# Gate-ranking scratch moved from SBUF into the ps_mid PSUM bank, and the GpSimd low-part subtraction split into quarter rows

A Trainium2 kernel in raw Bass, reviewed for correctness before it was run.

## The reference

~~~python
import numpy as np
import jax
import jax.numpy as jnp
def _softmax(x, axis=-1):
    return jax.nn.softmax(x, axis=axis)
def _gelu(x):
    return jax.nn.gelu(x, approximate=True)
def _silu(x):
    return jax.nn.silu(x)
def _sigmoid(x):
    return jax.nn.sigmoid(x)
def _layernorm(x, axis=-1, eps=1e-05):
    m = jnp.mean(x, axis=axis, keepdims=True)
    v = jnp.var(x, axis=axis, keepdims=True)
    return (x - m) / jnp.sqrt(v + eps)
def _scatter_add(tgt, idx, src, axis=0):
    return tgt.at[idx].add(src)
def _segment_sum(src, seg, n):
    return jax.ops.segment_sum(src, seg, n)
kernel_name = 'mk_flamingo_gated_d1_seqx_r2_70709e'
def setup_inputs(seed: int=0):
    np.random.seed(seed)
    _w = jnp.asarray
    def _rec_inputs():
        import jax
        import jax.numpy as jnp
        _rk = jax.random.key(seed)
        x = -0.000125 + 0.9999 * jax.random.normal(jax.random.fold_in(_rk, 1), (2, 1024, 2048), jnp.float32)
        _lenS = 1024 - jax.random.randint(jax.random.fold_in(_rk, 7), (2,), 0, max(1, 1024 // 4) + 1, jnp.int32)
        _lenS2 = 2048 - jax.random.randint(jax.random.fold_in(_rk, 8), (2,), 0, max(1, 2048 // 4) + 1, jnp.int32)
        _ctx_4096P = jax.random.normal(jax.random.fold_in(_rk, 11), (2, 16, 2048), jnp.float32)
        _ctx_4096c = jax.random.dirichlet(jax.random.fold_in(_rk, 511), 0.3 * jnp.ones((16,), jnp.float32), (2, 2048))
        _ctx_4096t = jnp.einsum('bsk,bkd->bsd', _ctx_4096c, _ctx_4096P)
        _ctx_4096t = _ctx_4096t * jax.lax.rsqrt(jnp.mean(jnp.square(_ctx_4096t)) + 1e-12) * 0.953939
        ctx_4096 = -5.72187e-05 + 0.999849 * (_ctx_4096t + 0.3 * jax.random.normal(jax.random.fold_in(_rk, 611), (2, 2048, 2048), jnp.float32))
        _g = jax.random.normal(jax.random.fold_in(_rk, 9001), (2, 1), jnp.float32)
        _g = jnp.sign(_g) * jnp.maximum(jnp.abs(_g), 1.0) + (_g == 0) * 1.0
        g_xattn = _g[0]
        g_ffn = _g[1]
        return (x, ctx_4096, g_xattn, g_ffn)
    x, ctx_4096, g_xattn, g_ffn = _rec_inputs()
    def _L0_xattn_setup():
        import jax, jax.numpy as jnp
        import numpy as np
        QMIN = 0.0
        QMAX = 255.0
        def fake_quant(x, scale, zp):
            s = scale.reshape(())
            z = zp.reshape(())
            q = jnp.clip(jnp.round(x / s + z), QMIN, QMAX)
            return (q - z) * s
        key = jax.random.key(seed)
        k1, k2 = jax.random.split(key)
        B, M, K, N = (4, 1024, 2048, 2048)
        x1 = jax.random.normal(k1, (B, M, K), dtype=jnp.float32)
        x2 = jax.random.normal(k2, (B, K, N), dtype=jnp.float32)
        x1_scale = jnp.full((1,), 8.0 / 255.0, dtype=jnp.float32)
        x1_zp = jnp.full((1,), 128.0, dtype=jnp.float32)
        x2_scale = jnp.full((1,), 8.0 / 255.0, dtype=jnp.float32)
        x2_zp = jnp.full((1,), 128.0, dtype=jnp.float32)
        return {'x1': x1, 'x2': x2, 'x1_scale': x1_scale, 'x1_zp': x1_zp, 'x2_scale': x2_scale, 'x2_zp': x2_zp}
    _L0_xattn_all = _L0_xattn_setup()
    _L0_xattn_in = {k: v for k, v in _L0_xattn_all.items() if k in ('x1_scale', 'x1_zp', 'x2_scale', 'x2_zp')}
    del _L0_xattn_all
    def _L0_ffn_setup():
        import jax, jax.numpy as jnp
        import numpy as np
        LORA_R = 16
        SCALE = 16.0 / np.sqrt(16.0)
        NUM_EXPERTS = 4
        TOP_K = 2
        IN_F = 2048
        OUT_F = 2048
        key = jax.random.key(seed)
        k_x, k_a, k_b, k_r = jax.random.split(key, 4)
        x = jax.random.normal(k_x, (2, 1024, IN_F), dtype=jnp.float32)
        A = jax.random.normal(k_a, (NUM_EXPERTS, LORA_R, IN_F), dtype=jnp.float32) * (1.0 / np.sqrt(IN_F))
        B = jax.random.normal(k_b, (NUM_EXPERTS, OUT_F, LORA_R), dtype=jnp.float32) * 0.02
        Wr = jax.random.normal(k_r, (NUM_EXPERTS, IN_F), dtype=jnp.float32) * 0.02
        return {'x': x, 'A': A, 'B': B, 'Wr': Wr}
    _L0_ffn_all = _L0_ffn_setup()
    _L0_ffn_in = {k: v for k, v in _L0_ffn_all.items() if k in ('A', 'B', 'Wr')}
    del _L0_ffn_all
    return {'x': x, 'ctx_4096': ctx_4096, 'g_xattn': g_xattn, 'g_ffn': g_ffn, 'L0_xattn_x1_scale': _L0_xattn_in['x1_scale'], 'L0_xattn_x1_zp': _L0_xattn_in['x1_zp'], 'L0_xattn_x2_scale': _L0_xattn_in['x2_scale'], 'L0_xattn_x2_zp': _L0_xattn_in['x2_zp'], 'L0_ffn_A': _L0_ffn_in['A'], 'L0_ffn_B': _L0_ffn_in['B'], 'L0_ffn_Wr': _L0_ffn_in['Wr']}
def reference(x, ctx_4096, g_xattn, g_ffn, L0_xattn_x1_scale, L0_xattn_x1_zp, L0_xattn_x2_scale, L0_xattn_x2_zp, L0_ffn_A, L0_ffn_B, L0_ffn_Wr):
    import jax
    import jax.numpy as jnp
    def _L0_xattn_ref(x1, x2, x1_scale, x1_zp, x2_scale, x2_zp):
        import jax, jax.numpy as jnp
        import numpy as np
        QMIN = 0.0
        QMAX = 255.0
        def fake_quant(x, scale, zp):
            s = scale.reshape(())
            z = zp.reshape(())
            q = jnp.clip(jnp.round(x / s + z), QMIN, QMAX)
            return (q - z) * s
        q1 = fake_quant(x1, x1_scale, x1_zp)
        q2 = fake_quant(x2, x2_scale, x2_zp)
        return jnp.matmul(q1, q2)
    def _L0_ffn_ref(x, A, B, Wr):
        import jax, jax.numpy as jnp
        import numpy as np
        LORA_R = 16
        SCALE = 16.0 / np.sqrt(16.0)
        NUM_EXPERTS = 4
        TOP_K = 2
        IN_F = 2048
        OUT_F = 2048
        orig_shape = x.shape
        flat = x.reshape(-1, orig_shape[-1])
        logits = flat @ Wr.T
        topk_vals, topk_idx = jax.lax.top_k(logits, TOP_K)
        T = flat.shape[0]
        neg_inf = jnp.finfo(logits.dtype).min
        sparse = jnp.full_like(logits, neg_inf)
        rows = jnp.arange(T)[:, None]
        sparse = sparse.at[rows, topk_idx].set(topk_vals)
        gates = jax.nn.softmax(sparse, axis=-1)
        mid = jnp.einsum('tf,erf->ter', flat, A)
        all_deltas = jnp.einsum('ter,eor->teo', mid, B) * SCALE
        delta = jnp.sum(gates[:, :, None] * all_deltas, axis=1)
        return delta.reshape(*orig_shape[:-1], -1)
    x = x + jnp.tanh(g_xattn[0]) * _L0_xattn_ref(_layernorm(x, axis=-1), ctx_4096, L0_xattn_x1_scale, L0_xattn_x1_zp, L0_xattn_x2_scale, L0_xattn_x2_zp)
    x = x + jnp.tanh(g_ffn[0]) * _L0_ffn_ref(_layernorm(x, axis=-1), L0_ffn_A, L0_ffn_B, L0_ffn_Wr)
    return x
_drawn_inputs = setup_inputs
def setup_inputs(seed=0):
    import zlib
    import numpy as np
    out = dict(_drawn_inputs(seed))
    spreads = {}
    factors = {'L0_ffn_A': 7.429, 'L0_ffn_B': 7.56, 'L0_ffn_Wr': 8.0}
    for name, (base, spread) in spreads.items():
        noise = np.random.default_rng([zlib.crc32(name.encode()), seed]).standard_normal(out[name].shape)
        drawn = base * np.exp(spread * noise) if base else spread * noise
        out[name] = jnp.asarray(drawn.astype(out[name].dtype))
    for name, factor in factors.items():
        out[name] = (out[name] * factor).astype(out[name].dtype)
    return out
~~~

## The kernel before

This version passed the check below.

Parts that the change does not touch are left out, as marked.

~~~python
from contextlib import ExitStack
import concourse.bass as bass
import concourse.mybir as mybir
ALU = mybir.AluOpType
ACT = mybir.ActivationFunctionType
AX = mybir.AxisListType
F32 = mybir.dt.float32
F32R = mybir.dt.float32r
BF16 = mybir.dt.bfloat16
F16 = mybir.dt.float16
I32 = mybir.dt.int32
U8 = mybir.dt.uint8
P = 128
BANK = 512
HALF = 1024
ROUND = 1.5 * 2.0 ** 23
QMAX = 255.0
EPS = 1e-5
BYTE_BASE = 1024.0
LORA_SCALE = 4.0
E, R = 4, 16
ER = E * R
J = ER + E
RING = 5
FIRST = 4
STEADY = 9
UNITS = 17
EXPONENT = 0x7F800000
TWICE_BIAS = float(0x7F000000)
def build(nc, x, ctx_in, params, lora_a, lora_b, out):
    B, M, D = x.shape
    K, N = ctx_in.shape[1:]
    KT, NB = K // P, N // BANK
    TILES = B * M // P
    PER_B = M // P
    LAST = TILES - 1
    HK = HALF // P
    assert (D, N, KT, NB, 2 * ER) == (2 * HALF, D, 16, 4, P)
    x_rows = x.rearrange("b m d -> (b m) d")
    out_rows = out.rearrange("b m d -> (b m) d")
    ctx_pairs = ctx_in.rearrange("b (j p two) n -> (b j) two p n", p=P, two=2)
    with ExitStack() as stack:
        def sb(name, shape, dt):
            return stack.enter_context(nc.sbuf_tensor(name, shape, dt))
        def sem(name):
            return stack.enter_context(nc.semaphore(name))
# ... lines 47 to 57 left out
        ident_f = sb("ident_f", [P, P], F32)
        scales = sb("scales", [P, 2, J], F32)
        mids = sb("mids", [P, J], F32)
        gated = sb("gated", [P, 2, ER], F32)
        gT_hi = sb("gT_hi", [P, P], F32R)
        gT_lo = sb("gT_lo", [P, P], F32R)
        rest_part = sb("rest_part", [P, 3, 2], BF16)
        rest_any = sb("rest_any", [P, 1], I32)
        SMALL = 340
# ... lines 67 to 80 left out
        par = small(6)
        inv_s = small(2)
        centre = small(2)
        neg_centre = small(2)
        low_centre = small(1)
        rest = small(2)
        rest_tmp = small(2)
        rest_flag = small(2)
        gates_raw = small(2)
        gain = small(2)
        half_neg = small(1)
        x_stats = small(NB, 6)
        x_mv = small(2)
        x_var = small(1)
        x_rstd = small(1)
        q_scale = small(2)
        q_neg = small(1)
        h_stats = small(2, NB, 6)
        h_mv = small(2, 2)
        h_var = small(1)
        h_rstd = small(2)
        h_bias = small(2)
        before = small(E, E)
        beats = small(E, 2, E)
        rank = small(E)
        neg_top = small(1)
        expd = small(E)
        kept = small(E, R)
        kept_sum = small(1)
        kept_inv = small(1)
        a_amax = small(J)
        a_max = small(1)
        a_pow = small(1)
        a_inv = small(1)
        def bank(name):
            return stack.enter_context(nc.psum_tensor(name, [P, BANK], F32))
        h_hi, h_lo = h_parts[:, 0, :], h_parts[:, 1, :]
        ps_main = [bank("ps_main0"), bank("ps_main1")]
        ps_turn = [bank("ps_turn0"), bank("ps_turn1")]
        ps_mid = bank("ps_mid")
        ps_gate = bank("ps_gate")
        ps_delta = [bank("ps_delta0"), bank("ps_delta1")]
        first_banks = [ps_turn, [ps_mid, ps_gate], ps_delta, ps_main]
        def product_bank(b, n):
            return first_banks[b][n % 2] if b < FIRST else ps_main[n % 2]
        def parts_done(b, n):
            if b >= FIRST:
                return NB * b + n + 1
            return 2 * b + n + 1 + (2 * FIRST - 2 if n >= 2 else 0)
        def place(i):
            return (0, i % KT, i // KT) if i < 2 * KT else (1, (i - 2 * KT) // 2, i % 2)
        late_unit = (8, 9, 10, 11, 12, 13, 14, 15, 16, 13, 14, 15, 14, 15, 15, 16)
        unit_of = [i % KT for i in range(3 * KT)] + list(late_unit)
        def unit_turn(i):
            had = [j for j in range(i) if unit_of[j] == unit_of[i]]
            return (had[-1] if had else None), len(had)
        par_loaded, a_loaded, b_loaded = sem("par_loaded"), sem("a_loaded"), sem("b_loaded")
        x_loaded = [[sem(f"x_loaded{r}{h}") for h in range(2)] for r in range(RING)]
        row_loaded = [sem(f"row_loaded{s}") for s in range(UNITS)]
        out_stored = [sem(f"out_stored{r}") for r in range(RING)]
        ident_zero, ident_ready, masks_ready = sem("ident_zero"), sem("ident_ready"), sem("masks_ready")
        par_step, consts_ready, tanh_done = sem("par_step"), sem("consts_ready"), sem("tanh_done")
        a_turned, a_step, a_scale_ready = sem("a_turned"), sem("a_step"), sem("a_scale_ready")
        a_part_step, a_ready, b_step, b_ready = sem("a_part_step"), sem("a_ready"), sem("b_step"), sem("b_ready")
        row_scaled, row_coded = sem("row_scaled"), sem("row_coded")
        x_stats_done, x_mv_ready, x_var_ready, x_rstd_ready = sem("x_stats_done"), sem("x_mv_ready"), sem("x_var_ready"), sem("x_rstd_ready")
# ... lines 147 to 149 left out
        h_stats_done, h_mv_ready, h_var_ready, h_rstd_ready = sem("h_stats_done"), sem("h_mv_ready"), sem("h_var_ready"), sem("h_rstd_ready")
        h_bias_ready, h2_ready, h_hi_ready, h_lo_ready = sem("h_bias_ready"), sem("h2_ready"), sem("h_hi_ready"), sem("h_lo_ready")
        hi_turned, hiT_ready = sem("hi_turned"), sem("hiT_ready")
        lo_turned, loT_ready = sem("lo_turned"), [sem("loT_ready0"), sem("loT_ready1")]
        hi_used, lo_used, mids_read, mids_scaled = sem("hi_used"), sem("lo_used"), sem("mids_read"), sem("mids_scaled")
        gate_step, top_ready, exp_done = sem("gate_step"), sem("top_ready"), sem("exp_done")
        gated_ready, gate_turned, gT_step, gT_ready = sem("gated_ready"), sem("gate_turned"), sem("gT_step"), sem("gT_ready")
        dve_waited, base_ready = sem("dve_waited"), sem("base_ready")
        delta_done, out_ready = sem("delta_done"), sem("out_ready")
        block = stack.enter_context(nc.Block())
        def wait(eng, s, value):
            if value > 0:
                eng.wait_ge(s, value)
        def batch(b):
            return b // PER_B
        def cols(n):
            return slice(n * BANK, (n + 1) * BANK)
        def half(h):
            return slice(h * HALF, (h + 1) * HALF)
        def as16(ps, dt):
            return ps[:, :].bitcast(dt)
# ... lines 171 to 177 left out
        spare_unit = q1T[:, 3, :, :].rearrange("p k m -> p (k m)").bitcast(F32)
        work = [work0[:, :], q1T[:, 1, :, :].rearrange("p k m -> p (k m)").bitcast(F32)]
        c_byte = c_code[:, :, :].rearrange("p s n -> p (s n)").bitcast(U8).rearrange("p (s n two) -> p s n two", s=2, two=2)[:, :, :, 0]
        x_pair = x_byte[:, :].bitcast(F16)
# ... lines 182 to 186 left out
        def _(sp):
            def load_x(b, h):
                if b == RING - 1:
                    sp.wait_ge(a_ready, 1)
                wait(sp, out_stored[b % RING], 32 * (b // RING))
                sp.dma_start(xr[:, b % RING, half(h)], x_rows[bass.ts(b, P), half(h)]).then_inc(x_loaded[b % RING][h], 16)
            def load_row(i):
                batch_of, k, h = place(i)
# ... lines 195 to 197 left out
                elif unit_of[i] == UNITS - 1:
                    sp.wait_ge(main_done, parts_done(3, 3))
                sp.dma_start(stage(i), ctx_pairs[(KT * batch_of + k) // 2, k % 2, :, half(h)]).then_inc(row_loaded[unit_of[i]], 16)
            def load_a():
                sp.dma_start(a_raw, lora_a).then_inc(a_loaded, 16)
            def load_b():
                sp.dma_start(b_raw, lora_b).then_inc(b_loaded, 16)
            def store(b, h):
                sp.wait_ge(out_ready, NB * b + 2 * h + 2)
                sp.dma_start(out_rows[bass.ts(b, P), half(h)], xr[:, b % RING, half(h)]).then_inc(out_stored[b % RING], 16)
            sp.dma_start(par[:, :], params.unsqueeze(0).to_broadcast([P, 6])).then_inc(par_loaded, 16)
            load_x(0, 0)
            load_x(0, 1)
# ... lines 211 to 287 left out
            for r in range(RING):
                sp.wait_ge(out_stored[r], 32 * len(range(r, TILES, RING)) + (32 if r == LAST % RING else 0))
        @block.gpsimd
        def _(pool):
            nc.gpsimd.memset(c_code[:, :, :], BYTE_BASE).then_inc(base_ready, 1)
            nc.gpsimd.memset(half_neg[:, :], -0.5).then_inc(masks_ready, 1)
            nc.gpsimd.memset(ident_h[:, :], 0.0).then_inc(ident_zero, 1)
            nc.gpsimd.memset(ident_f[:, :], 0.0).then_inc(ident_zero, 1)
            nc.gpsimd.memset(before[:, :, :], 1.0).then_inc(ident_zero, 1)
            pool.wait_ge(ident_zero, 3)
            for m in (ident_h, ident_f):
                nc.gpsimd.affine_select(out=m[:, :], in_=m[:, :], compare_op=ALU.not_equal, fill=1.0, base=0,
                                        pattern=[[-1, P]], channel_multiplier=1).then_inc(ident_ready, 1)
            nc.gpsimd.affine_select(out=before[:, :, :], in_=before[:, :, :], compare_op=ALU.is_gt, fill=0.0, base=0,
                                    pattern=[[1, E], [-1, E]], channel_multiplier=0).then_inc(masks_ready, 1)
            pool.wait_ge(masks_ready, 2)
            def power_x(b):
                pool.wait_ge(x_var_ready, b + 1)
                nc.gpsimd.tensor_tensor(x_rstd[:, :], x_var[:, :], half_neg[:, :], ALU.pow).then_inc(x_rstd_ready, 1)
            def power_h(b):
                pool.wait_ge(h_var_ready, b + 1)
                wait(pool, h2_ready, 2 * (b - 1))
                nc.gpsimd.tensor_tensor(h_rstd[:, b % 2:b % 2 + 1], h_var[:, :], half_neg[:, :], ALU.pow).then_inc(h_rstd_ready, 1)
            def low_part(b, h):
                pool.wait_ge(h2_ready, 2 * b + h + 1)
                pool.wait_ge(h_hi_ready, b + 1)
                wait(pool, lo_turned, 2 * (b - 1) + h + 1)
                nc.gpsimd.tensor_tensor(h_lo[:, half(h)], work[h], h_hi[:, half(h)], ALU.subtract).then_inc(h_lo_ready, 1)
            def split_a():
                a_view = a_raw.rearrange("p (k j) -> p k j", j=J)
                pool.wait_ge(a_loaded, 16)
                pool.wait_ge(a_scale_ready, 1)
                nc.gpsimd.tensor_tensor(a_view, a_view, scales[:, 1, :].unsqueeze(1).to_broadcast([P, KT, J]), ALU.mult).then_inc(a_part_step, 1)
                pool.wait_ge(a_part_step, 1)
                nc.gpsimd.tensor_copy(a_parts[:, :, 0, :], a_view).then_inc(a_part_step, 1)
                pool.wait_ge(a_part_step, 2)
                nc.gpsimd.tensor_tensor(a_parts[:, :, 1, :], a_view, a_parts[:, :, 0, :], ALU.subtract).then_inc(a_ready, 1)
            for b in range(0, 4):
                power_x(b)
            split_a()
            power_x(4)
            power_h(0)
            for b in range(1, 4):
                power_h(b)
                low_part(b - 1, 0)
                low_part(b - 1, 1)
            low_part(3, 0)
            low_part(3, 1)
            power_x(5)
            for b in range(6, 8):
                power_h(b - 2)
# ... lines 339 to 357 left out
        def _(act):
            act.wait_ge(par_loaded, 16)
            nc.scalar.activation(gates_raw[:, :], par[:, 4:6], ACT.Tanh).then_inc(tanh_done, 1)
            act.wait_ge(consts_ready, 1)
            act.wait_ge(base_ready, 1)
            def scale_row(i):
                act.wait_ge(row_loaded[unit_of[i]], 16 * (unit_turn(i)[1] + 1))
                wait(act, row_coded, i - 1)
                nc.scalar.activation(c_byte[:, i % 2, :], stage(i), ACT.Identity,
                                     bias=par[:, 3:4], scale=inv_s[:, 1:2]).then_inc(row_scaled, 1)
            def scale_x(b):
                act.wait_ge(q_scale_ready, b + 1)
                wait(act, q1_turned, b)
                nc.scalar.activation(x_byte[:, :], xr[:, b % RING, :], ACT.Identity,
                                     bias=q_scale[:, 1:2], scale=q_scale[:, 0:1]).then_inc(x_scaled, 1)
            def copy_q1T(b):
                act.wait_ge(q1_turned, b + 1)
                if b >= FIRST:
                    last_user = {FIRST: 0, FIRST + 1: 2}.get(b, b - 2)
                    act.wait_ge(main_done, parts_done(last_user, NB - 1))
                nc.scalar.activation(q1T_of(b).rearrange("p (j two) m -> p j two m", two=2),
                                     as16(turn_bank(b), U8).rearrange("p (j m two) -> p j two m", m=P, two=2),
                                     ACT.Identity, bias=neg_centre[:, 0:1], scale=1.0).then_inc(q1T_ready, 1)
            def high_part(b):
                act.wait_ge(h_bias_ready, b + 1)
                wait(act, hi_turned, 2 * b)
                wait(act, h_lo_ready, 2 * b)
                if b == 0:
                    act.wait_ge(b_ready, 1)
                nc.scalar.activation(h_hi[:, :], xr[:, b % RING, :], ACT.Identity,
                                     bias=h_bias[:, b % 2:b % 2 + 1], scale=h_rstd[:, b % 2:b % 2 + 1]).then_inc(h_hi_ready, 1)
            def normal_half(b, h):
                if b == 0 and h == 1:
                    act.wait_ge(main_done, parts_done(1, NB - 1))
                nc.scalar.activation(work[h], xr[:, b % RING, half(h)], ACT.Identity,
                                     bias=h_bias[:, b % 2:b % 2 + 1], scale=h_rstd[:, b % 2:b % 2 + 1]).then_inc(h2_ready, 1)
            def copy_hiT(b, h):
                act.wait_ge(hi_turned, 2 * b + h + 1)
                wait(act, lo_used, 2 * (b - 1) + h + 1)
                nc.scalar.copy(hT[:, h, :, :], as16(ps_turn[h], F16).rearrange("p (k m) -> p k m", m=P)).then_inc(hiT_ready, 1)
            def copy_loT(b):
                act.wait_ge(lo_turned, 2 * b + 1)
                act.wait_ge(hi_used, 2 * b + 1)
                nc.scalar.copy(hT[:, 0, :, :], as16(ps_turn[0], F16).rearrange("p (k m) -> p k m", m=P)).then_inc(loT_ready[0], 1)
            def gate_exp(b):
                act.wait_ge(top_ready, b + 1)
                nc.scalar.activation(expd[:, :], mids[:, ER:J], ACT.Exp, bias=neg_top[:, :], scale=1.0).then_inc(exp_done, 1)
            scale_row(0)
            scale_row(1)
            scale_x(0)
# ... lines 408 to 536 left out
        def _(pe):
# ... lines 538 to 540 left out
            def turn_q1(b, gates):
# ... lines 542 to 544 left out
                if b > FIRST:
                    wait_q1T(pe, b - 1)
                wait(pe, gT_ready, gates)
                for j in range(HK):
                    mm = pe.transpose(as16(turn_bank(b), F16)[:, j * P:(j + 1) * P], x_pair[:, j * P:(j + 1) * P], ident_h[:, :])
                mm.then_inc(q1_turned, 1)
            def rests(b, n, acc):
                r1 = [rest_part[:, c, 0:1].to_broadcast([P, P]) for c in range(3)]
                r2 = [rest_part[:, c, 1:2].to_broadcast([P, BANK]) for c in range(3)]
                with pe.Fori(0, KT) as k:
                    for c in range(3):
# ... lines 556 to 572 left out
                        pe.wait_ge(a_scale_ready, 1)
                for k in range(first, end):
                    pe.wait_ge(row_coded, h * KT + k + 1)
                    for n in (2 * h, 2 * h + 1):
                        product(b, n, k, general)
            def main(b, n, general, first=0, end=KT):
                if first == 0:
                    pe.wait_ge(x1_ready, parts_done(b, n - 2) if n >= 2 else parts_done(b - 1, n + 2))
                    if n == 0:
                        wait_q1T(pe, b)
                for k in range(first, end):
                    if b == PER_B and n % 2 == 0:
                        pe.wait_ge(row_coded, 2 * KT + 2 * k + n // 2 + 1)
                    product(b, n, k, general)
            def turn_hi(b, h):
                pe.wait_ge(h_hi_ready, b + 1)
                if b == 0:
                    pe.wait_ge(x1_ready, parts_done(0, 2 + h))
                wait(pe, loT_ready[h], b)
                for k in range(HK):
                    mm = pe.transpose(as16(ps_turn[h], F16)[:, k * P:(k + 1) * P], h_hi[:, (h * HK + k) * P:(h * HK + k + 1) * P], ident_h[:, :])
                mm.then_inc(hi_turned, 1)
            def turn_lo(b, h):
                pe.wait_ge(h_lo_ready, 2 * b + h + 1)
                pe.wait_ge(hiT_ready, 2 * b + h + 1)
                for k in range(HK):
                    mm = pe.transpose(as16(ps_turn[h], F16)[:, k * P:(k + 1) * P], h_lo[:, (h * HK + k) * P:(h * HK + k + 1) * P], ident_h[:, :])
                mm.then_inc(lo_turned, 1)
            def mid_hi(b, h):
                pe.wait_ge(hiT_ready, 2 * b + h + 1)
                if h == 0:
                    wait(pe, mids_read, b)
                    if b == 0:
                        pe.wait_ge(x1_ready, parts_done(1, 2))
                        pe.wait_ge(a_ready, 1)
                for k in range(HK):
                    kk = h * HK + k
                    mm = pe.matmul(ps_mid[:, 0:2 * J], hT[:, h, k, :], a_parts[:, kk, :, :].rearrange("p c j -> p (c j)"),
                                   start=(kk == 0), stop=False)
                mm.then_inc(hi_used, 1)
            def mid_lo(b, h):
                pe.wait_ge(loT_ready[h], b + 1)
                for k in range(HK):
                    kk = h * HK + k
                    mm = pe.matmul(ps_mid[:, J:2 * J], hT[:, h, k, :], a_parts[:, kk, 0, :], start=False, stop=(kk == KT - 1))
                mm.then_inc(lo_used, 1)
            def turn_gate(b, q1):
# ... lines 620 to 622 left out
                if q1 > FIRST:
                    wait_q1T(pe, q1 - 1)
                wait(pe, gT_ready, b)
                pe.transpose(ps_gate[:, 0:P], gated[:, :, :].rearrange("p d j -> p (d j)"), ident_f[:, :]).then_inc(gate_turned, 1)
            def delta(b, n):
                pe.wait_ge(gT_step, b + 1)
                if b == 0 and n < 2:
                    pe.wait_ge(x1_ready, parts_done(2, 2 + n))
                    pe.wait_ge(b_ready, 1)
                wait(pe, out_ready, NB * b + n - 1)
                pe.matmul(ps_delta[n % 2][:, :], gT_hi[:, :], lora_bT[:, cols(n)], start=True, stop=False)
                pe.wait_ge(gT_ready, b + 1)
# ... lines 635 to 651 left out
            def spread_scales():
                pe.wait_ge(a_step, 4)
                pe.matmul(ps_main[1][:, P:P + J], a_pow[0:J, :].to_broadcast([J, P]), ident_f[0:J, 0:J], start=True, stop=True)
                pe.matmul(ps_main[1][:, P + J:P + 2 * J], a_inv[0:J, :].to_broadcast([J, P]), ident_f[0:J, 0:J], start=True,
                          stop=True).then_inc(a_turned, 1)
            def program(general):
# ... lines 658 to 957 left out
        GATE_STEPS = 7
        @block.vector
        def _(dve):
            def parameters():
# ... lines 962 to 964 left out
                dve.wait_ge(par_step, 2)
                nc.vector.tensor_scalar(centre[:, :], centre[:, :], ROUND, -ROUND, ALU.add, ALU.add).then_inc(par_step, 1)
                dve.wait_ge(par_step, 3)
                nc.vector.tensor_scalar(neg_centre[:, :], centre[:, :], -1.0, None, ALU.mult).then_inc(par_step, 1)
                nc.vector.tensor_scalar(low_centre[:, :], centre[:, 1:2], -1.0, -BYTE_BASE, ALU.mult, ALU.add).then_inc(par_step, 1)
                dve.wait_ge(par_step, 5)
                dve.sem_inc(consts_ready, 1)
            def rests_of_points():
                nc.vector.tensor_tensor(rest[:, :], centre[:, :], par[:, 2:4], ALU.subtract).then_inc(par_step, 1)
                dve.wait_ge(par_step, 6)
                nc.vector.tensor_copy(rest_part[:, 0, :], rest[:, :]).then_inc(par_step, 1)
                nc.vector.tensor_scalar(rest_flag[:, :], rest[:, :], 0.0, None, ALU.not_equal).then_inc(par_step, 1)
                dve.wait_ge(par_step, 8)
                nc.vector.tensor_tensor(rest_tmp[:, :], rest[:, :], rest_part[:, 0, :], ALU.subtract).then_inc(par_step, 1)
                nc.vector.tensor_reduce(rest_any[:, :], rest_flag[:, :], AX.X, ALU.max).then_inc(par_step, 1)
                dve.wait_ge(par_step, 10)
                nc.vector.tensor_copy(rest_part[:, 1, :], rest_tmp[:, :]).then_inc(par_step, 1)
                dve.wait_ge(par_step, 11)
                nc.vector.tensor_tensor(rest_part[:, 2, :], rest_tmp[:, :], rest_part[:, 1, :], ALU.subtract).then_inc(par_step, 1)
                dve.wait_ge(tanh_done, 1)
                nc.vector.tensor_scalar(gain[:, 0:1], gates_raw[:, 0:1], par[:, 0:1], par[:, 1:2], ALU.mult, ALU.mult).then_inc(par_step, 1)
                nc.vector.tensor_scalar(gain[:, 1:2], gates_raw[:, 1:2], LORA_SCALE, None, ALU.mult).then_inc(par_step, 1)
                dve.wait_ge(par_step, 14)
                dve.sem_inc(consts_ready, 1)
            def code_row(i):
                batch_of, k, h = place(i)
                dve.wait_ge(row_scaled, i + 1)
                nc.vector.tensor_scalar(q2[:, batch_of, k, half(h)], c_code[:, i % 2, :], low_centre[:, :], None, ALU.add).then_inc(row_coded, 1)
            def stats_x(b, h):
                dve.wait_ge(x_loaded[b % RING][h], 16 * (b // RING + 1))
                for n in (2 * h, 2 * h + 1):
                    nc.vector.bn_stats(x_stats[:, n, :], xr[:, b % RING, cols(n)]).then_inc(x_stats_done, 1)
            def var_x(b):
# ... lines 998 to 1000 left out
                dve.wait_ge(x_mv_ready, b + 1)
                nc.vector.tensor_scalar(x_var[:, :], x_mv[:, 1:2], EPS, None, ALU.add).then_inc(x_var_ready, 1)
            def scale_of_x(b):
                dve.wait_ge(x_rstd_ready, b + 1)
                wait(dve, x_scaled, b)
                nc.vector.tensor_scalar(q_scale[:, 0:1], x_rstd[:, :], inv_s[:, 0:1], None, ALU.mult).then_inc(q_step, 1)
                nc.vector.tensor_scalar(q_neg[:, :], x_rstd[:, :], inv_s[:, 0:1], -1.0, ALU.mult, ALU.mult).then_inc(q_step, 1)
                dve.wait_ge(q_step, 2 * b + 2)
                nc.vector.tensor_scalar(q_scale[:, 1:2], x_mv[:, 0:1], q_neg[:, :], par[:, 2:3], ALU.mult, ALU.add).then_inc(q_scale_ready, 1)
            def copy_q1T(b):
                dve.wait_ge(q1_turned, b + 1)
                nc.vector.tensor_scalar(q1T_of(b).rearrange("p (j two) m -> p j two m", two=2),
                                        as16(turn_bank(b), U8).rearrange("p (j m two) -> p j two m", m=P, two=2),
                                        neg_centre[:, 0:1], None, ALU.add).then_inc(q1T_first, 1)
            def largest_of_a():
                dve.wait_ge(a_loaded, 16)
                nc.vector.tensor_reduce(a_amax[:, :], a_raw.rearrange("p (k j) -> p j k", j=J), AX.X, ALU.max,
                                        apply_absolute_value=True).then_inc(a_step, 1)
            def powers_of_a():
                dve.wait_ge(a_turned, 1)
                nc.vector.tensor_reduce(a_max[0:J, :], ps_main[1][0:J, 0:P], AX.X, ALU.max).then_inc(a_step, 1)
                dve.wait_ge(a_step, 2)
                nc.vector.tensor_scalar(a_pow[0:J, :].bitcast(I32), a_max[0:J, :].bitcast(I32), EXPONENT, None, ALU.bitwise_and).then_inc(a_step, 1)
                dve.wait_ge(a_step, 3)
                nc.vector.tensor_scalar(a_inv[0:J, :].bitcast(I32), a_pow[0:J, :].bitcast(I32), -1.0, TWICE_BIAS,
                                        ALU.mult, ALU.add).then_inc(a_step, 1)
            def copy_scales():
                dve.wait_ge(a_turned, 2)
                nc.vector.tensor_copy(scales[:, :, :].rearrange("p s j -> p (s j)"), ps_main[1][:, P:P + 2 * J]).then_inc(a_scale_ready, 1)
            def high_of_b():
                dve.wait_ge(b_loaded, 16)
                nc.vector.tensor_scalar(lora_bT[:, :], b_raw, gain[:, 1:2], None, ALU.mult).then_inc(b_step, 1)
            def low_of_b():
                dve.wait_ge(b_step, 1)
                nc.vector.scalar_tensor_tensor(out=lora_bT[ER:P, :], in0=b_raw[ER:P, :], scalar=gain[ER:P, 1:2],
                                               in1=lora_bT[ER:P, :].bitcast(F32), op0=ALU.mult, op1=ALU.subtract).then_inc(b_ready, 1)
            def add_main(b, n):
                dve.wait_ge(main_done, parts_done(b, n))
                x1 = xr[:, b % RING, cols(n)]
                nc.vector.scalar_tensor_tensor(out=x1, in0=product_bank(b, n)[:, :], scalar=gain[:, 0:1], in1=x1,
                                               op0=ALU.mult, op1=ALU.add).then_inc(x1_ready, 1)
            def stats_h(b, n):
                dve.wait_ge(x1_ready, parts_done(b, n))
                nc.vector.bn_stats(h_stats[:, b % 2, n, :], xr[:, b % RING, cols(n)]).then_inc(h_stats_done, 1)
            def var_h(b):
                dve.wait_ge(h_stats_done, NB * (b + 1))
                dve.sem_inc(dve_waited, 1)
                nc.vector.bn_aggr(h_mv[:, b % 2, :], h_stats[:, b % 2, :, :].rearrange("p n s -> p (n s)")).then_inc(h_mv_ready, 1)
                dve.wait_ge(h_mv_ready, b + 1)
                wait(dve, h_rstd_ready, b)
                nc.vector.tensor_scalar(h_var[:, :], h_mv[:, b % 2, 1:2], EPS, None, ALU.add).then_inc(h_var_ready, 1)
            def bias_h(b):
                dve.wait_ge(h_rstd_ready, b + 1)
                nc.vector.tensor_scalar(h_bias[:, b % 2:b % 2 + 1], h_mv[:, b % 2, 0:1], h_rstd[:, b % 2:b % 2 + 1], -1.0,
                                        ALU.mult, ALU.mult).then_inc(h_bias_ready, 1)
            def copy_loT(b):
                dve.wait_ge(lo_turned, 2 * b + 2)
                dve.wait_ge(hi_used, 2 * b + 2)
                nc.vector.tensor_copy(hT[:, 1, :, :], as16(ps_turn[1], F16).rearrange("p (k m) -> p k m", m=P)).then_inc(loT_ready[1], 1)
            def step(b, n):
                dve.wait_ge(gate_step, GATE_STEPS * b + n)
            def rank_gates(b):
                dve.wait_ge(lo_used, 2 * b + 2)
                nc.vector.tensor_reduce(mids[:, :], ps_mid[:, 0:2 * J].rearrange("p (c j) -> p j c", j=J), AX.X, ALU.add).then_inc(mids_read, 1)
                dve.wait_ge(mids_read, b + 1)
                nc.vector.tensor_tensor(mids[:, :], mids[:, :], scales[:, 0, :], ALU.mult).then_inc(mids_scaled, 1)
                dve.wait_ge(mids_scaled, b + 1)
                logits = mids[:, ER:J]
                each = logits.unsqueeze(1).to_broadcast([P, E, E])
                own = logits.unsqueeze(2).to_broadcast([P, E, E])
                nc.vector.tensor_reduce(neg_top[:, :], logits, AX.X, ALU.max, negate=True).then_inc(top_ready, 1)
                nc.vector.tensor_tensor(beats[:, :, 0, :], each, own, ALU.is_gt).then_inc(gate_step, 1)
                nc.vector.tensor_tensor(beats[:, :, 1, :], each, own, ALU.is_equal).then_inc(gate_step, 1)
                step(b, 2)
                nc.vector.tensor_tensor(beats[:, :, 1, :], beats[:, :, 1, :], before[:, :, :], ALU.mult).then_inc(gate_step, 1)
                step(b, 3)
                nc.vector.tensor_reduce(rank[:, :], beats[:, :, :, :].rearrange("p e c j -> p e (c j)"), AX.X, ALU.add).then_inc(gate_step, 1)
            def weigh(b):
                step(b, 4)
                dve.wait_ge(exp_done, b + 1)
                nc.vector.scalar_tensor_tensor(out=kept[:, :, :], in0=rank[:, :].unsqueeze(2).to_broadcast([P, E, R]), scalar=1.5,
                                               in1=expd[:, :].unsqueeze(2).to_broadcast([P, E, R]),
                                               op0=ALU.is_lt, op1=ALU.mult).then_inc(gate_step, 1)
                step(b, 5)
                nc.vector.tensor_reduce(kept_sum[:, :], kept[:, :, 0], AX.X, ALU.add).then_inc(gate_step, 1)
                step(b, 6)
                nc.vector.reciprocal(kept_inv[:, :], kept_sum[:, :]).then_inc(gate_step, 1)
                step(b, 7)
                nc.vector.scalar_tensor_tensor(out=gated[:, :, :], in0=mids[:, 0:ER].unsqueeze(1).to_broadcast([P, 2, ER]),
                                               scalar=kept_inv[:, :],
                                               in1=kept[:, :, :].rearrange("p e r -> p (e r)").unsqueeze(1).to_broadcast([P, 2, ER]),
                                               op0=ALU.mult, op1=ALU.mult).then_inc(gated_ready, 1)
            def split_gate(b):
                dve.wait_ge(gate_turned, b + 1)
                wait(dve, delta_done, NB * b)
                nc.vector.tensor_copy(gT_hi[:, :], ps_gate[:, 0:P]).then_inc(gT_step, 1)
                dve.wait_ge(gT_step, b + 1)
                nc.vector.tensor_tensor(gT_lo[:, :], ps_gate[:, 0:P], gT_hi[:, :].bitcast(F32), ALU.subtract).then_inc(gT_ready, 1)
            def add_delta(b, n):
                dve.wait_ge(delta_done, NB * b + n + 1)
                x1 = xr[:, b % RING, cols(n)]
                src = ps_main[n - 2] if b == LAST and n >= 2 else ps_delta[n % 2]
                nc.vector.tensor_tensor(x1, src[:, :], x1, ALU.add).then_inc(out_ready, 1)
            parameters()
            stats_x(0, 0)
# ... lines 1106 to 1371 left out
                add_main(b, 0)
                stats_h(b, 0)
                add_delta(b - 2, 2)
                add_delta(b - 2, 3)
                if b < LAST:
                    stats_x(b + 1, 1)
                    var_x(b + 1)
                add_main(b, 1)
                stats_h(b, 1)
                if b < LAST:
                    scale_of_x(b + 1)
                copy_loT(b - 1)
                add_main(b, 2)
                rank_gates(b - 1)
                stats_h(b, 2)
                weigh(b - 1)
            split_gate(LAST - 1)
            add_main(LAST, 3)
            stats_h(LAST, 3)
            var_h(LAST)
            add_delta(LAST - 1, 0)
            bias_h(LAST)
            dve.wait_ge(h_bias_ready, TILES)
            dve.wait_ge(h_lo_ready, 2 * LAST)
            for h in range(2):
                nc.vector.tensor_scalar(work[h], xr[:, LAST % RING, half(h)], h_rstd[:, LAST % 2:LAST % 2 + 1],
                                        h_bias[:, LAST % 2:LAST % 2 + 1], ALU.mult, ALU.add).then_inc(h2_ready, 1)
            dve.wait_ge(h2_ready, 2 * TILES)
            dve.wait_ge(lo_turned, 2 * LAST)
            dve.wait_ge(h_hi_ready, TILES)
            for h in range(2):
                nc.vector.tensor_tensor(h_lo[:, half(h)], work[h], h_hi[:, half(h)], ALU.subtract).then_inc(h_lo_ready, 1)
            for n in range(1, NB):
                add_delta(LAST - 1, n)
            copy_loT(LAST)
            rank_gates(LAST)
            weigh(LAST)
            split_gate(LAST)
            for n in range(NB):
                add_delta(LAST, n)
def kernel(**inputs):
    import numpy as np
    import concourse.bacc as bacc
    from concourse.bass_utils import run_bass_kernel_spmd
    params = np.concatenate([np.asarray(inputs[n]).reshape(1) for n in (
        "L0_xattn_x1_scale", "L0_xattn_x2_scale", "L0_xattn_x1_zp", "L0_xattn_x2_zp", "g_xattn", "g_ffn")])
    a = np.asarray(inputs["L0_ffn_A"])
    b = np.asarray(inputs["L0_ffn_B"])
    a_rows = np.concatenate([a.reshape(ER, -1), np.asarray(inputs["L0_ffn_Wr"])], axis=0)
    a_cols = a_rows.T.reshape(-1, P, J).transpose(1, 0, 2).reshape(P, -1)
    b_cols = b.transpose(0, 2, 1).reshape(ER, -1)
    arrays, args = {}, []
    nc = bacc.Bacc("TRN2", target_bir_lowering=False, num_devices=1, dynamic_dma_scratch_size=128)
    for name, value in (("x", inputs["x"]), ("ctx_4096", inputs["ctx_4096"]), ("params", params), ("A", a_cols),
                        ("B", np.concatenate([b_cols, b_cols], axis=0))):
        value = np.ascontiguousarray(value)
        arrays[f"in_{name}"] = value
        args.append(nc.dram_tensor(f"in_{name}", value.shape, mybir.dt.from_np(value.dtype), kind="ExternalInput").ap())
    out = nc.dram_tensor("out_x", inputs["x"].shape, F32, kind="ExternalOutput").ap()
# ... lines 1431 to 1434 left out
~~~

## The change

The change keeps VectorE and GpSimd out of each other's way on their shared SBUF port. The small gate operations work in spare columns of `ps_mid`, so they take one operand from PSUM and one from SBUF; a second copy of the logits, `logits_too`, serves the comparisons. GpSimd's `low_part` now runs as two 512-column instructions per half, so each one holds the port for less time. The `h_lo_ready` and `mids_scaled` counts are rescaled to match.

~~~diff
--- before.py
+++ after.py
@@ -100,13 +100,10 @@
         h_var = small(1)
         h_rstd = small(2)
         h_bias = small(2)
         before = small(E, E)
-        beats = small(E, 2, E)
-        rank = small(E)
         neg_top = small(1)
         expd = small(E)
-        kept = small(E, R)
         kept_sum = small(1)
         kept_inv = small(1)
         a_amax = small(J)
         a_max = small(1)
@@ -119,8 +116,14 @@
         ps_turn = [bank("ps_turn0"), bank("ps_turn1")]
         ps_mid = bank("ps_mid")
         ps_gate = bank("ps_gate")
         ps_delta = [bank("ps_delta0"), bank("ps_delta1")]
+        after = [3 * J, 3 * J + E, 3 * J + E + 2 * E * E, 3 * J + 2 * E + 2 * E * E, 3 * J + 2 * E + 2 * E * E + ER]
+        mids_sum = ps_mid[:, 2 * J:3 * J]
+        logits_too = ps_mid[:, after[0]:after[1]]
+        beats = ps_mid[:, after[1]:after[2]].rearrange("p (a b c) -> p a b c", b=2, c=E)
+        rank = ps_mid[:, after[2]:after[3]]
+        kept = ps_mid[:, after[3]:after[4]].rearrange("p (e r) -> p e r", r=R)
         first_banks = [ps_turn, [ps_mid, ps_gate], ps_delta, ps_main]
         def product_bank(b, n):
             return first_banks[b][n % 2] if b < FIRST else ps_main[n % 2]
         def parts_done(b, n):
@@ -311,9 +314,12 @@
             def low_part(b, h):
                 pool.wait_ge(h2_ready, 2 * b + h + 1)
                 pool.wait_ge(h_hi_ready, b + 1)
                 wait(pool, lo_turned, 2 * (b - 1) + h + 1)
-                nc.gpsimd.tensor_tensor(h_lo[:, half(h)], work[h], h_hi[:, half(h)], ALU.subtract).then_inc(h_lo_ready, 1)
+                for c in range(2):
+                    part = slice(c * BANK, (c + 1) * BANK)
+                    nc.gpsimd.tensor_tensor(h_lo[:, half(h)][:, part], work[h][:, part], h_hi[:, half(h)][:, part],
+                                            ALU.subtract).then_inc(h_lo_ready, 1)
             def split_a():
                 a_view = a_raw.rearrange("p (k j) -> p k j", j=J)
                 pool.wait_ge(a_loaded, 16)
                 pool.wait_ge(a_scale_ready, 1)
@@ -380,9 +386,9 @@
                                      ACT.Identity, bias=neg_centre[:, 0:1], scale=1.0).then_inc(q1T_ready, 1)
             def high_part(b):
                 act.wait_ge(h_bias_ready, b + 1)
                 wait(act, hi_turned, 2 * b)
-                wait(act, h_lo_ready, 2 * b)
+                wait(act, h_lo_ready, 4 * b)
                 if b == 0:
                     act.wait_ge(b_ready, 1)
                 nc.scalar.activation(h_hi[:, :], xr[:, b % RING, :], ACT.Identity,
                                      bias=h_bias[:, b % 2:b % 2 + 1], scale=h_rstd[:, b % 2:b % 2 + 1]).then_inc(h_hi_ready, 1)
@@ -592,9 +598,9 @@
                 for k in range(HK):
                     mm = pe.transpose(as16(ps_turn[h], F16)[:, k * P:(k + 1) * P], h_hi[:, (h * HK + k) * P:(h * HK + k + 1) * P], ident_h[:, :])
                 mm.then_inc(hi_turned, 1)
             def turn_lo(b, h):
-                pe.wait_ge(h_lo_ready, 2 * b + h + 1)
+                pe.wait_ge(h_lo_ready, 4 * b + 2 * h + 2)
                 pe.wait_ge(hiT_ready, 2 * b + h + 1)
                 for k in range(HK):
                     mm = pe.transpose(as16(ps_turn[h], F16)[:, k * P:(k + 1) * P], h_lo[:, (h * HK + k) * P:(h * HK + k + 1) * P], ident_h[:, :])
                 mm.then_inc(lo_turned, 1)
@@ -1060,26 +1066,27 @@
             def step(b, n):
                 dve.wait_ge(gate_step, GATE_STEPS * b + n)
             def rank_gates(b):
                 dve.wait_ge(lo_used, 2 * b + 2)
-                nc.vector.tensor_reduce(mids[:, :], ps_mid[:, 0:2 * J].rearrange("p (c j) -> p j c", j=J), AX.X, ALU.add).then_inc(mids_read, 1)
+                nc.vector.tensor_reduce(mids_sum, ps_mid[:, 0:2 * J].rearrange("p (c j) -> p j c", j=J), AX.X, ALU.add).then_inc(mids_read, 1)
                 dve.wait_ge(mids_read, b + 1)
-                nc.vector.tensor_tensor(mids[:, :], mids[:, :], scales[:, 0, :], ALU.mult).then_inc(mids_scaled, 1)
-                dve.wait_ge(mids_scaled, b + 1)
+                nc.vector.tensor_tensor(mids[:, :], mids_sum, scales[:, 0, :], ALU.mult).then_inc(mids_scaled, 1)
+                nc.vector.tensor_tensor(logits_too, mids_sum[:, ER:J], scales[:, 0, ER:J], ALU.mult).then_inc(mids_scaled, 1)
+                dve.wait_ge(mids_scaled, 2 * b + 2)
                 logits = mids[:, ER:J]
-                each = logits.unsqueeze(1).to_broadcast([P, E, E])
+                each = logits_too.unsqueeze(1).to_broadcast([P, E, E])
                 own = logits.unsqueeze(2).to_broadcast([P, E, E])
                 nc.vector.tensor_reduce(neg_top[:, :], logits, AX.X, ALU.max, negate=True).then_inc(top_ready, 1)
                 nc.vector.tensor_tensor(beats[:, :, 0, :], each, own, ALU.is_gt).then_inc(gate_step, 1)
                 nc.vector.tensor_tensor(beats[:, :, 1, :], each, own, ALU.is_equal).then_inc(gate_step, 1)
                 step(b, 2)
                 nc.vector.tensor_tensor(beats[:, :, 1, :], beats[:, :, 1, :], before[:, :, :], ALU.mult).then_inc(gate_step, 1)
                 step(b, 3)
-                nc.vector.tensor_reduce(rank[:, :], beats[:, :, :, :].rearrange("p e c j -> p e (c j)"), AX.X, ALU.add).then_inc(gate_step, 1)
+                nc.vector.tensor_reduce(rank, beats[:, :, :, :].rearrange("p e c j -> p e (c j)"), AX.X, ALU.add).then_inc(gate_step, 1)
             def weigh(b):
                 step(b, 4)
                 dve.wait_ge(exp_done, b + 1)
-                nc.vector.scalar_tensor_tensor(out=kept[:, :, :], in0=rank[:, :].unsqueeze(2).to_broadcast([P, E, R]), scalar=1.5,
+                nc.vector.scalar_tensor_tensor(out=kept[:, :, :], in0=rank.unsqueeze(2).to_broadcast([P, E, R]), scalar=1.5,
                                                in1=expd[:, :].unsqueeze(2).to_broadcast([P, E, R]),
                                                op0=ALU.is_lt, op1=ALU.mult).then_inc(gate_step, 1)
                 step(b, 5)
                 nc.vector.tensor_reduce(kept_sum[:, :], kept[:, :, 0], AX.X, ALU.add).then_inc(gate_step, 1)
@@ -1391,17 +1398,17 @@
             var_h(LAST)
             add_delta(LAST - 1, 0)
             bias_h(LAST)
             dve.wait_ge(h_bias_ready, TILES)
-            dve.wait_ge(h_lo_ready, 2 * LAST)
+            dve.wait_ge(h_lo_ready, 4 * LAST)
             for h in range(2):
                 nc.vector.tensor_scalar(work[h], xr[:, LAST % RING, half(h)], h_rstd[:, LAST % 2:LAST % 2 + 1],
                                         h_bias[:, LAST % 2:LAST % 2 + 1], ALU.mult, ALU.add).then_inc(h2_ready, 1)
             dve.wait_ge(h2_ready, 2 * TILES)
             dve.wait_ge(lo_turned, 2 * LAST)
             dve.wait_ge(h_hi_ready, TILES)
             for h in range(2):
-                nc.vector.tensor_tensor(h_lo[:, half(h)], work[h], h_hi[:, half(h)], ALU.subtract).then_inc(h_lo_ready, 1)
+                nc.vector.tensor_tensor(h_lo[:, half(h)], work[h], h_hi[:, half(h)], ALU.subtract).then_inc(h_lo_ready, 2)
             for n in range(1, NB):
                 add_delta(LAST - 1, n)
             copy_loT(LAST)
             rank_gates(LAST)
~~~

## The check

The check is the build for the chip, then a run in the instruction-level simulator with its race detector on. The run must end, and the outputs must be finite and agree with the reference within bounds. The ways it can end:

A. it passes
B. a data race: two accesses to the same memory (SBUF, PSUM or DRAM) that nothing orders, a PSUM bank conflict among them
C. a semaphore race: a wait that different increments can meet, or an increment or clear that is not ordered with a wait and can change what the wait sees
D. deadlock or hang: instructions wait on each other for ever, whether the build finds the cycle, the simulator stops, or the run times out
E. NaN or inf turns up in an output or on the way
F. wrong values: finite, but they differ from the reference by more than the check allows
G. a read of memory that was never written or still holds another tile's data, or an access out of bounds
H. the build refuses the kernel: no space, an operand or instruction that the hardware rules do not allow, or a check of the builder such as low-precision accumulation
I. the chip stops the program with an error

## The review, before the run

**Layout of ps_mid.** J = 68, so the matmul sums occupy columns 0–135 and `mids_sum` 136–203. `logits_too` is 204–207, `beats` 208–239, `rank` 240–243 and `kept` 244–307. Nothing overlaps and 308 < 512. All of it is fp32, so the PSUM write-dtype rule holds. The `small` pool only loses entries.

**One PSUM input per VectorE instruction.** The Trainium skill's PSUM page says a second PSUM tensor input reads as zeros.
- `mids` and `logits_too`: `mids_sum` (PSUM) with `scales` (SBUF).
- `beats`: `each` is `logits_too` (PSUM) and `own` is `mids` (SBUF). The tie step pairs `beats` with `before` (SBUF).
- `kept`: `rank` (PSUM) with `expd` (SBUF).
- `gated`: `mids` (SBUF) with `kept` (PSUM).

No instruction has two. Both logit copies come from the same product, so `is_equal` and `is_gt` stay consistent.

**Same-engine order.** `mids_sum` is read after `mids_read >= b + 1`. `mids_scaled` rises twice per tile and is awaited at `2 * b + 2`. `gate_step` still rises 7 times, so `GATE_STEPS` holds. `gate_exp` follows `top_ready`, which follows both scaled copies. Every scratch column is written before it is read.

**h_lo_ready.** GpSimd adds 4 per tile. `turn_lo` waits for `4 * b + 2 * h + 2`, meaning both quarters of that half. `high_part` waits for `4 * b`. The last tile waits for `4 * LAST`, then VectorE adds 2 per half, giving `4 * LAST + 2` and `+ 4`, which are the values `turn_lo(LAST, h)` needs. The quarters are disjoint and carry the old waits. An increment of 2 on a compute instruction appears nowhere else in the visible code, so a small builder risk remains.

**PSUM written bits.** `mid_hi` with `start=(kk == 0)` clears bits over the bank, not data. `copy_scales` already reads columns whose bits a later start cleared. VectorE writes leave the bits alone, and the matmuls touch only columns 0–135.

**Least trusted: PE against VectorE in ps_mid.** VectorE used to leave the bank at the `mids_read` increment. It now stays until `gated` has read `kept`. PE's guard is unchanged: `wait(pe, mids_read, b)` in `mid_hi(b, 0)`. By itself that lets PE write the bank while VectorE works on `beats`, `rank` and `kept` of tile b-1. Disjoint columns do not help, since the hazard is per bank and quadrant.

In the steady part another chain covers it.
- The VectorE tail shows `weigh(b - 1)`, then `split_gate(LAST - 1)`, `var_h(LAST)` and `bias_h(LAST)`.
- `split_gate` waits for `gate_turned`, which must follow `gated_ready`.
- `mid_hi(b)` needs `hiT_ready`, hence `h_hi_ready` and `h_bias_ready`, hence `bias_h(b)`.

So `turn_gate(b - 1)` precedes `mid_hi(b)` on PE, or the earlier version would have deadlocked.

For the catch-up tiles this cannot be closed from the visible lines. GpSimd runs `power_h(b)` before `low_part(b - 1, …)` for b = 1..3, so `bias_h(b)` may precede `rank_gates(b - 1)`. There, safety rests on PE issuing `turn_gate(b - 1)` before `mid_hi(b, 0)` in the omitted program. Tile 0's output must be stored before its ring slot is reloaded for tile 5, which favours an early `turn_gate(0)` but does not prove it. Waiting on `gated_ready` in `mid_hi` would settle it.

**Tile 1's product in ps_mid.** `mid_hi(0, 0)` waits for `parts_done(1, 2)`, so that product has been drained before any scratch is written.

**Numerics.** The sums, scaling and subtraction are the same fp32 operations on the same operands.

Chances: A 50%, B 35%, C 2%, D 2%, E 1%, F 2%, G 2%, H 5%, I 1%.

Forecast: A

## The result

The version failed with a data race.

~~~text
PsumBankConflict: PSUM bank conflict (core 0): PE WRITE(ps_mid) and the earlier DVE WRITE(ps_mid) both use PSUM bank 4, partitions 0-31, and nothing orders them: the earlier instruction is DVE instruction #154 and engine PE is only synchronized with DVE instructions through #147. Two engines may not access one 2048-byte PSUM bank within the same 32-partition quadrant at the same time, reads included and whether or not their bytes overlap (here partitions 0-127 on DVE and 0-127 on PE): the bank is one single-ported RAM per partition and the hardware does not arbitrate. On trn2 the NEFF runs to completion and NRT reports TRAINIUM_NC_ERROR_TYPE_PSUM_COLLISION (NRT_EXEC_COMPLETED_WITH_ERR, code 1004), a colliding read can return corrupted data and a colliding Activation or DVE write is mostly dropped; measured for every pairing of a PE write, an Activation read or write and a DVE read or write in one block, clean across quadrants and across banks. Order the two with a semaphore wait, or put them on different banks. (neuron-cc's scheduler fences such pairs, in a pass concourse does not run; Tile serializes the accesses to each PSUM bank.)
Prior Instruction I-9850 : DVE TensorReduce wait:S[gate_step]>=3 out=[dt.float32@ps_mid_set+240:[[512, 128], [1, 4]]] in=[dt.float32@ps_mid_set+208:[[512, 128], [8, 4], [1, 8]]] op=AluOpType.add axis=AxisListType.X  update:S[gate_step]++1
Current Instruction I-7093 :  PE Matmult wait:S[mids_read]>=1 out=[dt.float32@ps_mid_set:[[512, 128], [1, 136]]] in=[dt.float16@a_parts_set:[[2176, 128], [1, 136]], dt.float16@hT_set:[[2048, 128], [1, 128]]] start_tensor_calc=True stop_tensor_calc=False tile_size=(128, 128) tile_position=(0, 0) 
~~~

## The repair

A later version passed the same check. Against the failing version:

~~~diff
--- before.py
+++ after.py
@@ -601,19 +601,19 @@
             def turn_lo(b, h):
                 pe.wait_ge(h_lo_ready, 4 * b + 2 * h + 2)
                 pe.wait_ge(hiT_ready, 2 * b + h + 1)
                 for k in range(HK):
                     mm = pe.transpose(as16(ps_turn[h], F16)[:, k * P:(k + 1) * P], h_lo[:, (h * HK + k) * P:(h * HK + k + 1) * P], ident_h[:, :])
                 mm.then_inc(lo_turned, 1)
             def mid_hi(b, h):
                 pe.wait_ge(hiT_ready, 2 * b + h + 1)
                 if h == 0:
-                    wait(pe, mids_read, b)
+                    wait(pe, gated_ready, b)
                     if b == 0:
                         pe.wait_ge(x1_ready, parts_done(1, 2))
                         pe.wait_ge(a_ready, 1)
                 for k in range(HK):
                     kk = h * HK + k
                     mm = pe.matmul(ps_mid[:, 0:2 * J], hT[:, h, k, :], a_parts[:, kk, :, :].rearrange("p c j -> p (c j)"),
                                    start=(kk == 0), stop=False)
                 mm.then_inc(hi_used, 1)
             def mid_lo(b, h):
~~~

## Why

The fault is a guard that no longer matches how long VectorE uses the bank. PE enters `ps_mid` for a new tile in `mid_hi`, and at `h == 0` the wait for VectorE to leave the bank was `wait(pe, mids_read, b)`. In the earlier version that was enough. `mids_read` was raised by the `tensor_reduce` that summed the bank into `mids` in SBUF, and in the gate code that was VectorE's last access to `ps_mid`.

The change moved `mids_sum`, `logits_too`, `beats`, `rank` and `kept` into columns 136–307 of the same bank. VectorE then stays in the bank after `mids_read`. It reads `mids_sum` twice, writes and reads `logits_too`, `beats` and `rank`, and writes and reads `kept`. The last access is the `gated` instruction, which reads `kept` and raises `gated_ready`. The guard was left at the reduction that writes `mids_sum`, which comes before all of these.

The message fits, instruction by instruction:
- The PE matmul has `wait:S[mids_read]>=1`, `start_tensor_calc=True` and 136 output columns. That is `mid_hi(1, 0)` at `k = 0`, since the guard's value is `b`.
- The earlier VectorE instruction is a `TensorReduce` to `ps_mid_set+240` with `wait:S[gate_step]>=3`. With `3 * J + E + 2 * E * E` = 240 this is `rank`, and `GATE_STEPS * b + 3` = 3 gives b = 0, so it belongs to `rank_gates(0)`.
- PE is synchronised with VectorE through #147 and the conflict is with #154. After the `mids_read` reduction, `rank_gates` issues `mids`, `logits_too`, `neg_top`, two `beats` comparisons, the tie product and `rank`, seven instructions. So #147 fits the reduction that raises `mids_read`.

The columns do not overlap (0–135 against 240–243). The conflict is over one bank and the same partitions, so disjoint columns give no protection.

The message also shows that PE had passed no later VectorE wait before `mid_hi(1, 0)`. A chain through `gated_ready` or `bias_h` covering #154 therefore did not exist for this tile. The PE program order is in lines left out. `turn_gate(0)` reads `gated`, so it has to be ordered after the instruction that raises `gated_ready`; had it come before `mid_hi(1, 0)`, PE would have been synchronised past #154. It can therefore be inferred that it came later.

The repair changes one line, to `wait(pe, gated_ready, b)`. `gated_ready` rises once per tile, so the value `b` means tile b-1 is finished. The `gated` instruction waits on `step(b, 7)`. Behind it the `gate_step` and `mids_scaled` waits cover every scratch write and the reads of `mids_sum`, `beats`, `rank` and `kept`. Its completion therefore comes after VectorE's last use of the bank. `mid_hi(b, 1)` and `mid_lo` accumulate onto what `mid_hi(b, 0)` starts and so follow it on PE, which covers them too. This is a real ordering, not a silenced check, and the repaired version passed.

These lines have nothing to do with it and stayed in the passing version: the quartered `low_part`, the waits at `4 * b`, `4 * b + 2 * h + 2` and `4 * LAST`, the increment by 2 on `h_lo_ready`, and the doubled `mids_scaled` count.

Three things are not settled. Later tiles may have conflicted too, since only one report is printed. It is not shown whether the steady-state tiles were safe under the old guard. The cost in time of PE's later start is also not shown.

## On a chip

Yes, it would do harm where the two accesses overlap in time: the Trainium skill's page "PSUM — Partial Sum Buffer" records that a PE write against a VectorE access in one bank and quadrant raises `PSUM_COLLISION`, even at disjoint columns, that a colliding VectorE write is mostly dropped, and that a colliding read can return wrong data. That could spoil ranks or kept gates, and the run would end with status 1004. How often the timing on a chip would meet is not shown.

## The review in hindsight

The review found the cause and chose the wrong letter. It named `wait(pe, mids_read, b)`, said that VectorE now stays until `gated` has read `kept`, noted that disjoint columns do not help, and proposed the wait on `gated_ready` that the repair uses. It even singled out the catch-up tiles, where the conflict occurred.

The step that went wrong is "Tile 0's output must be stored before its ring slot is reloaded for tile 5, which favours an early `turn_gate(0)` but does not prove it." That constraint only places tile 0's output before the reload for tile 5. It puts no bound on `turn_gate(0)` relative to `mid_hi(1, 0)`. The printed GpSimd order pointed the other way: `power_h(b)` precedes both halves of `low_part(b - 1, …)` for b = 1..3. Tile 1's normalisation could therefore be ready while tile 0's gates were still unranked, as the review itself observed.

The wait that `mid_hi` itself makes for VectorE to leave the bank released it too early, no printed line showed another wait ahead of it on PE for the first tiles, and the review left that suspicion open. An open suspicion with no closing line should have outweighed the hope of an omitted one. The checks on columns, operands and `h_lo_ready` counts were right. The doubt about the increment of 2 is settled by the repaired version, which keeps it and passes.

## What to carry to other kernels

When scratch data moves into a PSUM bank that another engine writes, find the semaphore that hands the bank back and check that it is not raised until every instruction that touches any column of that bank has completed. Disjoint columns do not separate two engines, since the hazard is per bank and 32-partition quadrant. A chain of other waits that covers the steady loop must be shown separately for the first tiles, where the engines may run in a different order.
